# A change to a kernel

A Trainium2 kernel in raw Bass. Each change is traced through the code before it is run; then its result is given, and at the end why.

## The inputs

From the reference program:

~~~python
kernel_name = 'mk_adj_resnorm_d2_adj_r2_fa58e3'
~~~

The reference program's inputs, by name, type and shape:

~~~text
x: float32 [128, 128, 128]
adj: float32 [128, 128]
L0_gnn_Wg0: float32 [128, 128]
L0_gnn_bg0: float32 [128]
L0_gnn_Wg1: float32 [128, 128]
L0_gnn_bg1: float32 [128]
L0_gnn_Wih: float32 [4, 512, 128]
L0_gnn_Whh: float32 [4, 512, 128]
L0_gnn_bih: float32 [4, 512]
L0_gnn_bhh: float32 [4, 512]
L1_gnn_W1: float32 [256, 128]
L1_gnn_b1: float32 [256]
L1_gnn_g1: float32 [256]
L1_gnn_be1: float32 [256]
L1_gnn_W2: float32 [128, 256]
L1_gnn_b2: float32 [128]
L1_gnn_g2: float32 [128]
L1_gnn_be2: float32 [128]
~~~

## The kernel

This version passes the check below. Parts that the changes do not touch are left out, as marked.

~~~python
import math
from contextlib import ExitStack
import numpy as np
import concourse.bass as bass
from concourse import mybir
F32 = mybir.dt.float32
F16 = mybir.dt.float16
F32R = mybir.dt.float32r
ALU = mybir.AluOpType
ACT = mybir.ActivationFunctionType
P = 128
BANK = 512
EPS = 1e-5
GB = 8
SKIPS = (2, 3, 4)
W_SCALE = 2.0 ** 6
A_SCALE = 2.0 ** 4
H_SCALE = 2.0 ** 14
GATES_FIRST = ("i", "g", "o")
GATES_NEXT = ("i", "g", "f", "o")
GATE_AT = {"i": 0, "f": 1, "g": 2, "o": 3}
LSTM_JOBS = [("lstm", 1, c) for c in range(2)] + [("lstm", p, k) for p in SKIPS for k in range(p)]
def gates_of(job):
    return GATES_FIRST if job[1] == 1 or job[2] == 0 else GATES_NEXT
def columns_of(job):
    return BANK if job[1] == 1 else GB * (P // job[1])
def matmul_us(columns, passes):
    return passes * (columns / 2.4 + 2.5) / 1e3
ROUNDED_US = 0.235
MIX_US = 2 * matmul_us(2 * P + 7, 1)
WIDE_US = 2 * matmul_us(2 * BANK, 1)
def vector_us(columns, rate=1):
    return (77 + columns / rate) / 960 - 0.01
def scalar_us(columns, pointers):
    return (51 + 93 * pointers + columns / 1.2) / 1e3
FRONT_PAIRED = 3
BACK_WIDE = 2
def front_stage(paired=False):
    ops, bank_free = [], None
    for stage, parts, before in (("mix0", 4, None), ("lin0", 1, "mix0"), ("lin1", 4, "lin0"), ("mix1", 4, "lin1")):
        for n in range(2):
            after = [(before, "out", n)] if before else []
            after += [bank_free] if bank_free and not paired else []
            for i in range(parts):
                ops.append(("PE", (stage, "product", n, i), MIX_US if parts == 4 else WIDE_US,
                            after if i == 0 else []))
            after = [(stage, "product", n, parts - 1)]
            if stage == "lin0":
                ops.append(("DVE", (stage, "biased", n), vector_us(BANK), after))
                after = [(stage, "biased", n)]
            ops.append(("DVE", (stage, "out", n), vector_us(BANK), after) if stage == "lin1" else
                       ("ACT", (stage, "out", n), scalar_us(BANK, 0) + (0.04 if stage == "lin0" else 0), after))
            if stage == "mix1":
                ops.append(("DVE", (stage, "low", n), vector_us(BANK), [(stage, "out", n)]))
            bank_free = (stage, {"lin0": "biased", "mix1": "low"}.get(stage, "out"), n)
    return ops
BANK_OF = {"i": 0, "g": 1, "f": 2, "o": 0}
def bank_of(job, gate):
    return 2 if gate == "o" and gates_of(job) == GATES_FIRST else BANK_OF[gate]
def bank_reader(job, gate):
    return [n for n in gates_of(job) if bank_of(job, n) == BANK_OF[gate]][-1]
def lstm_stage():
    ops, prev = [], None
    for job in LSTM_JOBS:
        n = columns_of(job)
        gates = gates_of(job)
        if job[1] == 1:
            for gate in gates:
                after = [("mix1", "low", job[2])] if gate == "i" else []
                after += [(prev, "act", gate)] if job[2] == 1 else []
                ops.append(("PE", (job, "gate", gate), 3 * ROUNDED_US, after))
        elif job[2] == 0:
            for gate in gates:
                ops.append(("PE", (job, "gate", gate), matmul_us(n, 3), [(prev, "low")]))
        else:
            for gate in "igf":
                ops.append(("PE", (job, "input", gate), matmul_us(n, 3), [(prev, "act", bank_reader(prev, gate))]))
            for gate in "ig":
                ops.append(("PE", (job, "high", gate), matmul_us(n, 2), [(prev, "high")]))
            for gate in "ig":
                ops.append(("PE", (job, "gate", gate), matmul_us(n, 1), [(prev, "low")]))
            ops.append(("PE", (job, "gate", "f"), matmul_us(n, 3), []))
            ops.append(("PE", (job, "input", "o"), matmul_us(n, 3), [(job, "act", "i")]))
            ops.append(("PE", (job, "gate", "o"), matmul_us(n, 3), []))
        for gate in gates:
            after = [(LSTM_JOBS[0], "hidden")] if gate == "o" and job == LSTM_JOBS[1] else []
            ops.append(("ACT", (job, "act", gate), scalar_us(n, 1), [(job, "gate", gate)] + after))
            if gate == "g":
                ops.append(("DVE", (job, "new"), vector_us(n), [(job, "act", "g")]))
            if gate == "f":
                ops.append(("DVE", (job, "kept"), vector_us(n), [(job, "act", "f")]))
                ops.append(("DVE", (job, "cell"), vector_us(n), [(job, "kept")]))
        ops.append(("ACT", (job, "tanh"), scalar_us(n, 0) + 0.04, [(job, "cell" if "f" in gates else "new")]))
        ops.append(("DVE", (job, "hidden"), vector_us(n), [(job, "tanh")]))
        ops.append(("DVE", (job, "high"), vector_us(n, 2), [(job, "hidden")]))
        ops.append(("DVE", (job, "low"), vector_us(n), [(job, "high")]))
        prev = job
    return ops
def back_stage(wide=False):
    ops = []
    for n in range(2):
        for i in range(2):
            after = [("back", "residual", 0)] if n and not wide else [(LSTM_JOBS[-1], "low")]
            ops.append(("PE", ("back", "tokens", n, i), matmul_us(P + 12, 4), after if i == 0 else []))
        ops.append(("DVE", ("back", "residual", n), vector_us(BANK), [("back", "tokens", n, 1)]))
    for n in range(2):
        ops.append(("DVE", ("back", "stats", n), 0.81, [("back", "residual", n)]))
    for n in range(3):
        ops.append(("DVE", ("back", "moments", n), (0.25, 0.15, 0.08)[n],
                    [("back", "moments", n - 1) if n else ("back", "stats", 1)]))
    ops.append(("POOL", ("back", "rstd"), 1.62, [("back", "moments", 2)]))
    for n in range(2):
        ops.append(("DVE", ("back", "normed", n), 1.02, [("back", "rstd")]))
    for n in range(2):
        for i in range(4):
            after = [("back", "normed", n)] + ([("back", "mixed_low", 0)] if n and not wide else [])
            ops.append(("PE", ("back", "mix", n, i), MIX_US, after if i == 0 else []))
        ops.append(("ACT", ("back", "mixed", n), scalar_us(BANK, 0), [("back", "mix", n, 3)]))
        ops.append(("DVE", ("back", "mixed_low", n), vector_us(BANK), [("back", "mixed", n)]))
    for n in range(4):
        after = ("back", "mixed_low", min(n, 1)) if wide else ("back", "z_stats", n - 1) if n else ("back", "mixed_low", 1)
        ops.append(("PE", ("back", "z", n), matmul_us(BANK, 3), [after]))
        ops.append(("ACT", ("back", "z_stored", n), scalar_us(BANK, 1), [("back", "z", n)]))
        ops.append(("DVE", ("back", "z_stats", n), vector_us(BANK), [("back", "z_stored", n)]))
    return ops
# ... lines 126 to 140 left out
def count_signals():
    total, at = {}, {}
    for _, op, _, _ in front_stage() + lstm_stage() + back_stage():
        name = signal_of(op)
        if name:
            total[name] = total.get(name, 0) + 1
            at[op] = total[name]
    return total, at
EARLIER = {
# ... lines 150 to 159 left out
SIGNAL_US = {"PE": {"ACT": 0.21, "DVE": 0.2, "PE": 4.0}, "ACT": {"PE": 0.29, "DVE": 0.16},
             "DVE": {"PE": 0.18, "DVE": 0.13, "ACT": 0.13, "POOL": 0.16}, "POOL": {"DVE": 0.2}}
AHEAD = {("DVE", "odd"): 0.1, ("DVE", "even"): 0.1, ("DVE", "front"): 0.3, ("DVE", "back"): -0.15,
         ("ACT", "back"): 0.4}
AHEAD_KIND = {("ACT", "mix0", "out"): 0.75, ("ACT", "lin0", "out"): -0.05, ("ACT", "lstm", 3): 0.05,
              ("ACT", "back", "z_stored"): -0.15, ("DVE", "back", "residual"): 0.1, ("DVE", "back", "stats"): 0.05}
AHEAD_LAST = {("back", 3): 0.15, ("front", 1): 0.1, ("back", 1): -0.2, ("front", 0): -0.05, ("odd", 0): -0.05}
AHEAD_OP = {
# ... lines 168 to 279 left out
def ahead(engine, stream, op, from_last):
    kind = op[0][0:2] if isinstance(op[0], tuple) else op[0:2]
    return (AHEAD_OP.get((engine, stream, op), 0) + AHEAD.get((engine, stream), 0) + AHEAD_KIND.get((engine, *kind), 0)
            + AHEAD_LAST.get((stream, from_last), 0))
def plan_order(halves):
    streams = {"front": (lambda q: front_stage(q < FRONT_PAIRED), range(halves)),
               "even": (lambda q: lstm_stage(), range(0, halves, 2)),
               "odd": (lambda q: lstm_stage(), range(1, halves, 2)),
               "back": (lambda q: back_stage(q >= halves - BACK_WIDE), range(halves))}
    rank = {"front": 0, "back": 1, "even": 2, "odd": 2}
    engines = ("PE", "ACT", "DVE", "POOL")
    queue = {(s, e): [(q, *o[1:]) for q in qs for o in stage(q) if o[0] == e]
             for s, (stage, qs) in streams.items() for e in engines}
    at = dict.fromkeys(queue, 0)
    done, free, order = {}, dict.fromkeys(engines, 0.0), {e: [] for e in engines}
# ... lines 295 to 318 left out
def cut_order(halves):
    order = plan_order(halves)
    cuts = [t for t, q, op in order["PE"] if op == ("mix0", "product", 0, 0) and q % 2 == 0]
    chunks = {e: [[(q - 2 * k, op) for t, q, op in ops
                   if (k == 0 or t >= cuts[k]) and (k + 1 == len(cuts) or t < cuts[k + 1])]
                  for k in range(len(cuts))] for e, ops in order.items()}
    runs = [(k0, k1) for k0 in range(1, len(cuts)) for k1 in range(k0 + 1, len(cuts))
            if all(c[k] == c[k0] for c in chunks.values() for k in range(k0, k1))
            and all(q + 2 * k0 >= by for c in chunks.values() for q, op in c[k0] for by, _ in EARLIER.get(op, ()))]
    return chunks, max(runs, key=lambda r: r[1] - r[0])
def gnn_lstm_kernel(nc, x, adj, adjT, w0, b0_rep, w1, b1_rep, wih1, b_ih, b_hh, wr, gw1, gw2, vec1, vec2, out):
    HALVES = x.shape[0]
    GROUPS = HALVES // 2
    HW = GB * P
    CHUNKS = HALVES * 2
    PER, AT = count_signals()
    CHUNK_OF, (LOOP_FROM, LOOP_TO) = cut_order(HALVES)
    x1_dram = nc.dram_tensor("x1_kept", [HALVES, P, HW], F32, kind="Internal").ap()
    with ExitStack() as ctx:
        def sb(name, shape, dt=F32):
            return ctx.enter_context(nc.sbuf_tensor(name, shape, dt))
        def sem(name):
            return ctx.enter_context(nc.semaphore(name))
        adj_sb = sb("adj_sb", [P, P])
        adjT_sb = sb("adjT_sb", [P, P])
        ahatT = sb("ahatT", [P, P])
        ident = sb("ident", [P, P])
        ident16 = sb("ident16", [P, P], F16)
# ... lines 347 to 356 left out
        gw1_hi = sb("gw1_hi", [P, 2, P], F16)
        gw1_lo = sb("gw1_lo", [P, 2, P], F16)
        gw2_sb = sb("gw2_sb", [P, 2, P])
        v1_sb = sb("v1_sb", [P, 3, 2])
        v2_sb = sb("v2_sb", [P, 3])
        small = sb("small", [P, 16])
        neg_half = sb("neg_half", [P, GB])
        z = sb("z", [P, CHUNKS, 2, BANK])
        z_moments = sb("z_moments", [P, 2, CHUNKS, 6])
        x_front = sb("x_front", [P, 2, BANK])
# ... lines 367 to 371 left out
        def two(name, shape, dt=F32):
            return [sb(f"{name}{h}", shape, dt) for h in range(2)]
        h_hi = two("h_hi", [P, P, GB], F16)
        h_lo = two("h_lo", [P, P, GB], F16)
# ... lines 376 to 381 left out
        rows = rows_sb
        normed = normed_sb
# ... lines 384 to 393 left out
        bn, comb, veps, rstd, mean_rstd = (terms[name] for name, _ in shapes)
        mv = sb("mv", [P, 2, 2])
# ... lines 396 to 398 left out
        gate_bank = [[ctx.enter_context(nc.psum_tensor(f"gate_bank{h}{n}", [P, BANK], F32)) for n in range(3)]
                     for h in range(2)]
        front_bank = ctx.enter_context(nc.psum_tensor("front_bank", [P, BANK], F32))
        back_bank = ctx.enter_context(nc.psum_tensor("back_bank", [P, BANK], F32))
# ... lines 403 to 417 left out
        sem_split = sem("weights_split")
        sem_x = sem("x_front_loaded")
        sem_xb = sem("x_back_loaded")
        sem_kept = sem("x1_kept")
        lstm_signals = ("gates_full", "gate_ready", "tanh_cell", "cell_part", "hidden_part")
        S = {name: [sem(f"{name}{h}") for h in range(2)] if name in lstm_signals else sem(name) for name in PER}
        sem_bn1 = sem("bn1_step")
        sem_bn1_pow = sem("bn1_pow")
        r_ready = [sem(f"r_ready{h}") for h in range(2)]
        z2_full = [sem(f"z2_full{h}") for h in range(2)]
        z2_kept = [sem(f"z2_kept{h}") for h in range(2)]
        sem_bn2 = sem("bn2_step")
        sem_bn2_pow = sem("bn2_pow")
        y_scaled = [[sem(f"y_scaled{n}{u}") for u in range(4)] for n in range(2)]
        x1_back = sem("x1_back")
        y_full = [sem(f"y_full{u}") for u in range(4)]
        y_mom = [sem(f"y_moments{u}") for u in range(4)]
# ... lines 435 to 439 left out
        def signal(ins, op, h):
            name = signal_of(op)
            ins.then_inc(S[name][h] if name in lstm_signals else S[name], 1)
        def wait(eng, op, g, h):
            name = signal_of(op)
            if name in lstm_signals:
                eng.wait_ge(S[name][h], g * PER[name] + AT[op])
            else:
                eng.wait_ge(S[name], g * (2 * PER[name]) + (h * PER[name] + AT[op]))
        def wait_earlier(eng, op, g, h, by):
            h_then = (h - by) % 2
            g_then = g + (h - by) // 2 if (h - by) // 2 else g
            if not (isinstance(g_then, int) and g_then < 0):
                wait(eng, op, g_then, h_then)
        def loads(g, h, extra=0):
            return g * 32 + (16 * h + 16 + extra)
        def run(eng, engine, emit):
            def chunk(k, at):
                for q, op in CHUNK_OF[engine][at]:
                    emit(op, k + q // 2 if q // 2 else k, q % 2)
            for k in range(LOOP_FROM):
                chunk(k, k)
            with eng.Fori(LOOP_FROM, LOOP_TO) as k:
                chunk(k, LOOP_FROM)
            for k in range(LOOP_TO, len(CHUNK_OF[engine])):
                chunk(k, k)
        def paired(g, h):
            return isinstance(g, int) and 2 * g + h < FRONT_PAIRED
        def wide(g, h):
            return isinstance(g, int) and 2 * g + h >= HALVES - BACK_WIDE
        def agg(n):
            both = rows[:, n, :].bitcast(F16)
            return both[:, 0:BANK], both[:, BANK:2 * BANK]
        def front_to(g, h, n):
            return back_bank if paired(g, h) and n == 1 else front_bank
        def back_to(g, h, n):
            return gate_bank[0][n - 1] if wide(g, h) and n else back_bank
        free_at_start = [z2_kept, y_full, y_norm]
        FIRST_LOADS, LOADS = 4, 8
        STAY_WARM = 20
        TURN = 8
        WARM_UP = 8
        block = ctx.enter_context(nc.Block())
        def scale_z2(eng, n, t, u):
            eng.wait_ge(y_full[u], 2 * t + 1)
            eng.tensor_scalar(scaled[u][:, n, :],
                              z[:, bass.ds(8 * t + (2 * u + n), 1), 0, :].rearrange("p o n -> p (o n)"),
                              small[:, 1:2], small[:, 2:3], ALU.mult, ALU.add).then_inc(y_scaled[n][u], 1)
        def flat(t):
            return t.rearrange("p a n -> p (a n)")
        def half_of(dram, g, h):
            if isinstance(g, int):
                return dram[2 * g + h]
            return dram[bass.ds(2 * g + h, 1)].rearrange("o p n -> p (o n)")
        def x1_at(g, h):
            return z[:, bass.ds(4 * g + 2 * h, 2), 1, :]
        @block.sync
        def _(sp):
            sp.dma_start(adjT_sb[:], adjT).then_inc(sem_adjT, 16)
            sp.dma_start(flat(x_front[:]), x[0]).then_inc(sem_x, 16)
            for dst, src in ((adj_sb[:], adj), (w0_sb[:], w0), (bias0[:], b0_rep),
                             (w1_sb[:], w1)):
                sp.dma_start(dst, src).then_inc(sem_first, 16)
            for dst, src in ((bias1[:], b1_rep), (lstm_bias[:], b_ih), (bhh_sb[:], b_hh), (wih1_stage, wih1),
                             (gw1_stage, gw1), (gw2_sb[:], gw2), (v1_sb[:], vec1), (v2_sb[:], vec2)):
                sp.dma_start(dst, src).then_inc(sem_loaded, 16)
            sp.dma_start(w_stage, wr).then_inc(sem_wr, 16)
            sp.dma_start(flat(rows[:]), x[0]).then_inc(sem_xb, 16)
            def next_front(g, h):
                wait(sp, ("mix0", "product", 1, 3), g, h)
                g_next, h_next = (g, 1) if h == 0 else (g + 1, 0)
                sp.dma_start(flat(x_front[:]), half_of(x, g_next, h_next)).then_inc(sem_x, 16)
            def back(g, h, more=True):
                wait(sp, ("back", "normed", 1), g, h)
                sp.dma_start(half_of(x1_dram, g, h), flat(normed[:])).then_inc(sem_kept, 16)
                if more:
                    wait(sp, ("back", "z", 3), g, h)
                    g_next, h_next = (g, 1) if h == 0 else (g + 1, 0)
                    sp.dma_start(flat(rows[:]), half_of(x, g_next, h_next)).then_inc(sem_xb, 16)
            for q in range(4):
                next_front(q // 2, q % 2)
            back(0, 0)
            with sp.Fori(2, GROUPS - 1) as g:
                next_front(g, 0)
                back(g - 2, 1)
                next_front(g, 1)
                back(g - 1, 0)
            next_front(GROUPS - 1, 0)
            back(GROUPS - 3, 1)
            for q in range(HALVES - 4, HALVES):
                back(q // 2, q % 2, q + 1 < HALVES)
            sp.wait_ge(sem_kept, 16 * HALVES)
            with sp.Fori(0, GROUPS) as g:
                for h in range(2):
                    for c in range(2):
                        sp.wait_ge(z2_full[c], 2 * g + (h + 1))
                    sp.dma_start(x1_at(g, h), half_of(x1_dram, g, h).rearrange("p (a n) -> p a n", a=2)
                                 ).then_inc(x1_back, 16)
            def store(t, u):
                g, h = 2 * t + u // 2, u % 2
                sp.wait_ge(y_norm[u], t + 2)
                sp.dma_start(half_of(out, g, h).rearrange("p (a n) -> p a n", a=2), x1_at(g, h)).then_inc(y_out, 16)
            with sp.Fori(0, HALVES // 4 - 1) as t:
                for u in range(4):
# ... lines 544 to 546 left out
            for n in range(2):
                sp.wait_ge(y_last, n + 1)
                sp.dma_start(out[HALVES - 1][:, n * BANK:(n + 1) * BANK], z[:, CHUNKS - 2 + n, 1, :]
                             ).then_inc(y_out, 16)
            sp.wait_ge(y_out, 16 * (HALVES + 1))
        @block.gpsimd
        def _(pool):
            for pair in free_at_start:
                for s in pair:
                    pool.sem_inc(s, 1)
            nc.gpsimd.memset(ident[:], 0.0).then_inc(sem_ident, 1)
            nc.gpsimd.memset(neg_half[:], -0.5).then_inc(sem_ident, 1)
            pool.wait_ge(sem_ident, 2)
            nc.gpsimd.affine_select(out=ident[:], in_=ident[:], compare_op=ALU.not_equal, fill=1.0, base=0,
                                    pattern=[[-1, P]], channel_multiplier=1).then_inc(sem_ident, 1)
            pool.wait_ge(sem_degree, 4)
            nc.gpsimd.tensor_tensor(small[:, 3:4], small[:, 2:3], neg_half[:, 0:1], ALU.pow).then_inc(sem_setup_pool, 1)
            def emit(op, g, h):
                wait(pool, ("back", "moments", 2), g, h)
                signal(nc.gpsimd.tensor_tensor(rstd[0][:], veps[0][:], neg_half[:], ALU.pow), op, h)
            run(pool, "POOL", emit)
            pool.wait_ge(sem_bn1, 2)
            nc.gpsimd.tensor_tensor(small[:, 6:8], small[:, 4:6], neg_half[:, 0:2], ALU.pow).then_inc(sem_bn1_pow, 1)
            pool.wait_ge(sem_bn2, 2)
            nc.gpsimd.tensor_tensor(small[:, 13:14], small[:, 12:13], neg_half[:, 0:1], ALU.pow).then_inc(sem_bn2_pow, 1)
            pool.wait_ge(sem_bn2, 5)
            for u in range(4):
                scale_z2(pool, 1, 0, u)
            def row_powers(t, u):
                pool.wait_ge(y_mom[u], 4 * t + 4)
                nc.gpsimd.tensor_tensor(rstd[u][:], veps[u][:], neg_half[:], ALU.pow).then_inc(y_rstd[u], 1)
            for t in range(HALVES // 4):
                for u in range(4):
# ... lines 580 to 582 left out
        def window(t, p, k):
            nw = P // p
            return t[:, k:k + p * (nw - 1) + 1:p, :]
        def by_node(t):
            return t.rearrange("p (w b) -> p w b", b=GB)
        @block.tensor
        def _(pe):
            mm = nc.tensor.matmul
            def keep_warm(bank, count):
                for _ in range(count):
                    mm(bank[:], s_hi[0][:, 0:P], s_hi[0][:], start=True, stop=True)
# ... lines 594 to 642 left out
            def back_product(op, g, h):
# ... lines 644 to 646 left out
                if what == "tokens":
                    if (n, op[3]) == (0, 0):
                        wait(pe, (LSTM_JOBS[-1], "low"), g, h)
                        wait_earlier(pe, ("back", "z_stats", 3), g, h, 1)
                        if isinstance(g, int) and (g, h) == (0, 0):
                            wait(pe, ("mix1", "low", 1), (FRONT_PAIRED - 1) // 2, (FRONT_PAIRED - 1) % 2)
                    if (n, op[3]) == (1, 0) and alone:
                        wait(pe, ("back", "residual", 0), g, h)
                    for b in (2 * op[3], 2 * op[3] + 1):
                        to = bank[:, b * P:(b + 1) * P]
                        mm(to, h_hi[h][:, :, 4 * n + b], ident16[:], start=True, stop=False)
                        ins = mm(to, h_lo[h][:, :, 4 * n + b], ident16[:], start=False, stop=True)
                elif what == "mix":
                    i = op[3]
                    if (n, i) == (0, 0) and isinstance(g, int) and (g, h) == (GROUPS - 1, 1):
                        keep_warm(front_bank, STAY_WARM)
                    if i == 0:
                        wait(pe, ("back", "normed", n), g, h)
                        if n == 1 and alone:
                            wait(pe, ("back", "mixed_low", 0), g, h)
                    if i == 0 and n == 0:
                        pe.wait_ge(sem_ahat, 1)
                    ins = mm(bank[:, i * P:(i + 1) * P], normed[:, n, i * P:(i + 1) * P], ahatT[:],
                             start=True, stop=True)
                else:
                    if alone:
                        wait(pe, ("back", "z_stats", n - 1) if n else ("back", "mixed_low", 1), g, h)
                    else:
                        wait(pe, ("back", "mixed_low", min(n, 1)), g, h)
# ... lines 676 to 682 left out
            def lstm_product(op, g, h):
# ... lines 684 to 710 left out
                def high_part(dst, w, v, start):
                    mm(dst, w[0], v[0], start=start, stop=False)
                    mm(dst, w[1], v[0], start=False, stop=False)
# ... lines 714 to 726 left out
                elif what == "high":
                    if gate == "i":
                        wait(pe, (prev, "high"), g, h)
                    high_part(to, w_rec, state, False)
                else:
                    if gate == "i":
                        wait(pe, (prev, "low"), g, h)
                    if gate in "fo":
                        high_part(to, w_rec, state, False)
                    signal(mm(to, w_rec[0], state[1], start=False, stop=True), op, h)
            run(pe, "PE", emit)
            keep_warm(front_bank, STAY_WARM)
            with pe.Fori(0, CHUNKS // TURN) as c:
                for m in range(TURN):
                    h = m % 2
                    pe.wait_ge(z2_kept[h], c * (TURN // 2) + (m // 2 + 1))
                    pe.wait_ge(r_ready[h], c * TURN + (m // 2 * 2 + 2))
                    for j in range(2):
                        last = mm(gate_bank[h][0][:], gw2_sb[:, j, :],
                                  z[:, bass.ds(c * TURN + m, 1), j, :].rearrange("p o n -> p (o n)"),
                                  start=(j == 0), stop=(j == 1))
                    last.then_inc(z2_full[h], 1)
            keep_warm(front_bank, STAY_WARM)
            pe.wait_ge(x1_back, 16 * HALVES)
            with pe.Fori(0, HALVES // 4) as t:
                for u in range(4):
                    pe.wait_ge(y_norm[u], t + 1)
                    for n in range(2):
# ... lines 755 to 759 left out
                        mm(to[:], ident[:], z[:, bass.ds(8 * t + (2 * u + n), 1), 1, :].rearrange("p o n -> p (o n)"),
                           start=False, stop=True, skip_group_check=True).then_inc(y_full[u], 1)
        @block.scalar
        def _(act):
            activation = nc.scalar.activation
            def emit(op, g, h):
# ... lines 766 to 795 left out
                else:
# ... lines 797 to 803 left out
                    else:
                        wait(act, (stage, "product", n, 3), g, h)
                        wait_earlier(act, (LSTM_JOBS[n], "gate", "o"), g, h, 1)
                        ins = activation(h1_hi[:, n, :].rearrange("p (t b) -> p t b", b=4),
                                         front_to(g, h, n)[:].rearrange("p (b t) -> p t b", b=4), ACT.Relu)
                signal(ins, op, h)
            run(act, "ACT", emit)
            wait(act, ("back", "z_stored", 3), GROUPS - 1, 1)
            act.wait_ge(sem_loaded, 16 * LOADS)
            act.wait_ge(sem_bn1, 5)
            with act.Fori(0, CHUNKS // 2) as c:
                for h in range(2):
                    for j in range(2):
                        at = z[:, bass.ds(2 * c + h, 1), j, :].rearrange("p o n -> p (o n)")
                        activation(at, at, ACT.Relu, bias=small[:, 10 + j:11 + j], scale=small[:, 8 + j:9 + j]
                                   ).then_inc(r_ready[h], 1)
            def normed_rows(t, u, last=False):
                act.wait_ge(y_shift[u], t + 1)
                for b in range(GB):
                    at = z[:, bass.ds(8 * t + (2 * u + b // 4), 1), 1, (b % 4) * P:(b % 4 + 1) * P]
                    ins = activation(at.rearrange("p o n -> p (o n)"),
                                     row_bank[u][b // 4][:, (b % 4) * P:(b % 4 + 1) * P], ACT.Identity,
                                     bias=mean_rstd[u][:, b:b + 1], scale=rstd[u][:, b:b + 1])
                    if last and b == 3:
                        ins.then_inc(y_last, 1)
                ins.then_inc(y_last if last else y_norm[u], 1)
            with act.Fori(0, HALVES // 4 - 1) as t:
                for u in range(4):
# ... lines 832 to 835 left out
        def _(dve):
# ... lines 837 to 860 left out
            def over4(t):
                return t[:].unsqueeze(1).broadcast_to([P, 4, P])
            def split_input_weights():
                ve.tensor_copy(wih1_hi[:], wih1_stage).then_inc(sem_wih, 1)
                dve.wait_ge(sem_wih, 1)
                ve.tensor_tensor(wih1_lo[:], wih1_stage, wih1_hi[:].bitcast(F32), ALU.subtract).then_inc(sem_wih, 1)
            def split_weights(s):
                if s == 0:
                    dve.wait_ge(sem_wr, 16)
                ve.tensor_scalar(w_hi[:, s], w_stage[:, s], W_SCALE, None, ALU.mult).then_inc(sem_degree, 1)
                dve.wait_ge(sem_degree, 6 + s)
                for m in range(2):
                    last = ve.scalar_tensor_tensor(out=w_lo[:, s, m, :], in0=w_stage[:, s, m, :], scalar=W_SCALE,
                                                   in1=w_hi[:, s, m, :], op0=ALU.mult, op1=ALU.subtract)
                last.then_inc(sem_split, 1)
            def prepare_back():
                ve.tensor_scalar(gw1_hi[:], gw1_stage, W_SCALE, None, ALU.mult).then_inc(sem_degree, 1)
                dve.wait_ge(sem_degree, 9)
                ve.scalar_tensor_tensor(out=gw1_lo[:], in0=gw1_stage, scalar=W_SCALE, in1=gw1_hi[:], op0=ALU.mult,
                                        op1=ALU.subtract).then_inc(sem_split, 1)
            def scale_ahat():
                dve.wait_ge(sem_setup_pe, 2)
                ve.tensor_scalar(ahatT[:], setup_bank[:, 0:P], small[:, 3:4], A_SCALE, ALU.mult, ALU.mult).then_inc(sem_ahat, 1)
# ... lines 884 to 891 left out
            def emit(op, g, h):
# ... lines 893 to 912 left out
                if isinstance(g, int) and (g, h) == (0, 0) and op in first_half:
                    first_half[op]()
            def row_stats(t, bn_t, n):
                for b in range(4):
                    last = ve.bn_stats(bn_t[:, 4 * n + b, :], t[:, b * P:(b + 1) * P])
                return last
            def row_moments(bn_t, comb_t, veps_t, step):
                mean_e, m2_e, mean_o, m2_o = (bn_t[:, :, n] for n in (1, 2, 4, 5))
                apart, m2, mean = (comb_t[:, n, :] for n in range(3))
                if step == 0:
                    ve.tensor_tensor(apart, mean_e, mean_o, ALU.subtract)
                    ve.scalar_tensor_tensor(out=m2, in0=m2_e, scalar=P * EPS, in1=m2_o, op0=ALU.add, op1=ALU.add)
                    return ve.tensor_tensor(mean, mean_e, mean_o, ALU.add)
                if step == 1:
                    ve.tensor_scalar(mean, mean, 0.5, None, ALU.mult)
                    return ve.scalar_tensor_tensor(out=apart, in0=apart, scalar=0.25, in1=apart, op0=ALU.mult,
                                                   op1=ALU.mult)
                return ve.scalar_tensor_tensor(out=veps_t[:], in0=m2, scalar=1.0 / P, in1=apart, op0=ALU.mult,
                                               op1=ALU.add)
            def normalize(src, dst, comb_t, rstd_t, n):
                for b in range(4 * n, 4 * n + 4):
                    at = slice(b * P, (b + 1) * P)
                    last = ve.tensor_scalar(flat(dst[:])[:, at], flat(src[:])[:, at], comb_t[:, 2, b:b + 1],
                                            rstd_t[:, b:b + 1], ALU.subtract, ALU.mult)
                return last
            def back_rows(op, g, h):
# ... lines 939 to 944 left out
                                                  in1=rows[:, n, :], op0=ALU.mult, op1=ALU.add)
                elif what == "stats":
                    wait(dve, ("back", "residual", n), g, h)
                    ins = row_stats(rows[:, n, :], bn[0], n)
                elif what == "moments":
                    wait(dve, ("back", "moments", n - 1) if n else ("back", "stats", 1), g, h)
                    ins = row_moments(bn[0], comb[0], veps[0], n)
                elif what == "normed":
                    if n == 0:
                        wait(dve, ("back", "rstd"), g, h)
                        if isinstance(g, int):
                            if 2 * g + h > 0:
                                dve.wait_ge(sem_kept, 16 * (2 * g + h))
                        else:
                            dve.wait_ge(sem_kept, loads(g, h, -16))
                    ins = normalize(rows, normed, comb[0], rstd[0], n)
                elif what == "mixed_low":
# ... lines 962 to 964 left out
                else:
                    wait(dve, ("back", "z_stored", n), g, h)
                    at = z_moments[:, n % 2, bass.ds(4 * g + (2 * h + n // 2), 1), :].rearrange("p o s -> p (o s)")
                    ins = ve.bn_stats(at, back_to(g, h, n)[:])
                signal(ins, op, h)
            def lstm_state(op, g, h):
# ... lines 971 to 987 left out
                else:
# ... lines 989 to 1000 left out
                        ins = ve.tensor_copy(hi, f)
                    else:
                        wait(dve, (job, "high"), g, h)
                        ins = ve.tensor_tensor(lo, f, hi, ALU.subtract)
                signal(ins, op, h)
            run(dve, "DVE", emit)
            wait(dve, ("back", "z_stats", 3), GROUPS - 1, 1)
            for j in range(2):
                last = ve.bn_aggr(mv[:, j, :], z_moments[:, j, :, :].rearrange("p c s -> p (c s)"))
            last.then_inc(sem_bn1, 1)
            dve.wait_ge(sem_bn1, 1)
            scale = 1.0 / (W_SCALE * A_SCALE)
            ve.scalar_tensor_tensor(out=small[:, 14:16], in0=mv[:, 0:2, 0], scalar=scale, in1=v1_sb[:, 0, :],
                                    op0=ALU.mult, op1=ALU.add)
            ve.tensor_scalar(small[:, 4:6], mv[:, 0:2, 1], scale ** 2, EPS, ALU.mult, ALU.add).then_inc(sem_bn1, 1)
            dve.wait_ge(sem_bn1_pow, 1)
            ve.tensor_tensor(small[:, 8:10], small[:, 6:8], v1_sb[:, 1, :], ALU.mult).then_inc(sem_bn1, 1)
            dve.wait_ge(sem_bn1, 3)
            ve.tensor_tensor(small[:, 14:16], small[:, 14:16], small[:, 8:10], ALU.mult).then_inc(sem_bn1, 1)
            dve.wait_ge(sem_bn1, 4)
            ve.tensor_tensor(small[:, 10:12], v1_sb[:, 2, :], small[:, 14:16], ALU.subtract).then_inc(sem_bn1, 1)
            with dve.Fori(0, CHUNKS // 2) as c:
                for h in range(2):
                    dve.wait_ge(z2_full[h], c + 1)
                    ve.bn_stats(z_moments[:, 0, bass.ds(2 * c + h, 1), :].rearrange("p o s -> p (o s)"),
                                gate_bank[h][0][:])
                    ve.tensor_scalar(z[:, bass.ds(2 * c + h, 1), 0, :].rearrange("p o n -> p (o n)"),
                                     gate_bank[h][0][:], v2_sb[:, 0:1], None, ALU.add).then_inc(z2_kept[h], 1)
            for h in range(2):
                dve.wait_ge(z2_kept[h], CHUNKS // 2 + 1)
            ve.bn_aggr(mv[:, 0, :], z_moments[:, 0, :, :].rearrange("p c s -> p (c s)")).then_inc(sem_bn2, 1)
            dve.wait_ge(sem_bn2, 1)
            ve.tensor_tensor(small[:, 14:15], mv[:, 0, 0:1], v2_sb[:, 0:1], ALU.add)
            ve.tensor_scalar_add(small[:, 12:13], mv[:, 0, 1:2], EPS).then_inc(sem_bn2, 1)
            dve.wait_ge(sem_bn2_pow, 1)
            ve.tensor_tensor(small[:, 1:2], small[:, 13:14], v2_sb[:, 1:2], ALU.mult).then_inc(sem_bn2, 1)
            dve.wait_ge(sem_bn2, 3)
            ve.tensor_tensor(small[:, 15:16], small[:, 14:15], small[:, 1:2], ALU.mult).then_inc(sem_bn2, 1)
            dve.wait_ge(sem_bn2, 4)
            ve.tensor_tensor(small[:, 2:3], v2_sb[:, 2:3], small[:, 15:16], ALU.subtract).then_inc(sem_bn2, 1)
            def row_terms(t, u, between):
                for n in range(2):
                    dve.wait_ge(y_full[u], 2 * t + n + 2)
                    last = row_stats(row_bank[u][n], bn[u], n)
                last.then_inc(y_mom[u], 1)
                for step in range(3):
                    dve.wait_ge(y_mom[u], 4 * t + step + 1)
                    row_moments(bn[u], comb[u], veps[u], step).then_inc(y_mom[u], 1)
                    between[step]()
            def row_shift(t, u):
                dve.wait_ge(y_rstd[u], t + 1)
                ve.scalar_tensor_tensor(out=mean_rstd[u][:], in0=comb[u][:, 2, :], scalar=-1.0, in1=rstd[u][:],
                                        op0=ALU.mult, op1=ALU.mult).then_inc(y_shift[u], 1)
            def four_rows(t, first, last):
                def nothing():
                    pass
                for u in range(4):
                    scale = nothing if last else lambda: scale_z2(dve, 0, t + 1, u)
                    if u:
                        shift = lambda: row_shift(t, u - 1)
                    else:
                        shift = nothing if first else lambda: row_shift(t - 1, 3)
                    row_terms(t, u, (shift, scale, nothing))
# ... lines 1064 to 1066 left out
            LAST = HALVES // 4 - 1
# ... lines 1068 to 1073 left out
INPUTS = ("x", "adj", "adjT", "w0", "b0_rep", "w1", "b1_rep", "wih1", "b_ih", "b_hh", "wr", "gw1", "gw2",
          "vec1", "vec2")
def kernel(**inputs):
# ... lines 1077 to 1101 left out
    for name in INPUTS:
        arrays[f"in_{name}"] = np.ascontiguousarray(laid[name])
        args.append(nc.dram_tensor(f"in_{name}", arrays[f"in_{name}"].shape, F32, kind="ExternalInput").ap())
    out = nc.dram_tensor("out", (nb // GB, P, GB * P), F32, kind="ExternalOutput").ap()
# ... lines 1106 to 1109 left out
~~~

## The check

Each version is built for the chip and then run in the instruction-level simulator with its race detector on. The run must end, and the outputs must be finite and agree with the reference within bounds. A version can fail by a data race, a semaphore race, a deadlock, NaN or inf, wrong values, a read of memory that it has not written, or a refusal by the build. The simulator fills memory that was never written with NaN and refuses most reads of bytes that still belong to an earlier tile. The race detector takes semaphore waits and drains, with what follows from them, as order. Queue order serves between TensorE's matmuls and transposes, except in the row-tile case below; on another engine it does not order a compute instruction's write after an earlier compute instruction's read, whatever the distance. It also counts as data races, when nothing orders them, two engines on one PSUM bank and 32-partition quadrant, reads included; two matmuls from different row tiles of one tiling mode into one bank and quadrant; and two Pool instructions in which different Q7 cores both read or both write the same 16 partitions, the cores being counted from each operand's start partition. A wait on an engine's compute instruction covers its earlier compute instructions. Most reads of SBUF or PSUM bytes last written under another tensor's name are refused, padding included.

## Change 1, to the kernel above

~~~diff
--- before.py
+++ after.py
@@ -285,7 +285,7 @@
     streams = {"front": (lambda q: front_stage(q < FRONT_PAIRED), range(halves)),
                "even": (lambda q: lstm_stage(), range(0, halves, 2)),
                "odd": (lambda q: lstm_stage(), range(1, halves, 2)),
-               "back": (lambda q: back_stage(q >= halves - BACK_WIDE), range(halves))}
+               "back": (lambda q: back_stage(q >= halves - BACK_WIDE), range(halves - 1))}
     rank = {"front": 0, "back": 1, "even": 2, "odd": 2}
     engines = ("PE", "ACT", "DVE", "POOL")
     queue = {(s, e): [(q, *o[1:]) for q in qs for o in stage(q) if o[0] == e]
@@ -421,8 +421,21 @@
         sem_kept = sem("x1_kept")
         lstm_signals = ("gates_full", "gate_ready", "tanh_cell", "cell_part", "hidden_part")
         S = {name: [sem(f"{name}{h}") for h in range(2)] if name in lstm_signals else sem(name) for name in PER}
+        last_tokens = sem("last_tokens")
+        last_residual = sem("last_residual")
+        last_moments = sem("last_moments")
+        last_rstd = sem("last_rstd")
+        last_normed = sem("last_normed")
+        last_mix = sem("last_mix")
+        last_mixed = sem("last_mixed")
+        last_low = sem("last_mixed_low")
+        last_z = sem("last_z")
+        last_z_stats = sem("last_z_stats")
+        last_z_stored = sem("last_z_stored")
+        early_moments = sem("early_z_moments")
         sem_bn1 = sem("bn1_step")
         sem_bn1_pow = sem("bn1_pow")
+        bn1_mean = sem("bn1_mean")
         r_ready = [sem(f"r_ready{h}") for h in range(2)]
         z2_full = [sem(f"z2_full{h}") for h in range(2)]
         z2_kept = [sem(f"z2_kept{h}") for h in range(2)]
@@ -474,6 +487,9 @@
             return back_bank if paired(g, h) and n == 1 else front_bank
         def back_to(g, h, n):
             return gate_bank[0][n - 1] if wide(g, h) and n else back_bank
+        last_bank = [front_bank, *gate_bank[1]]
+        last_mix_bank = last_bank[0:2]
+        warm_bank = gate_bank[0][2]
         free_at_start = [z2_kept, y_full, y_norm]
         FIRST_LOADS, LOADS = 4, 8
         STAY_WARM = 20
@@ -487,6 +503,8 @@
                               small[:, 1:2], small[:, 2:3], ALU.mult, ALU.add).then_inc(y_scaled[n][u], 1)
         def flat(t):
             return t.rearrange("p a n -> p (a n)")
+        def last_z_bank(n):
+            return last_bank[(0, 2, 1, 3)[n]]
         def half_of(dram, g, h):
             if isinstance(g, int):
                 return dram[2 * g + h]
@@ -526,8 +544,10 @@
                 back(g - 1, 0)
             next_front(GROUPS - 1, 0)
             back(GROUPS - 3, 1)
-            for q in range(HALVES - 4, HALVES):
-                back(q // 2, q % 2, q + 1 < HALVES)
+            for q in range(HALVES - 4, HALVES - 1):
+                back(q // 2, q % 2, q + 2 < HALVES)
+            sp.wait_ge(last_normed, 2)
+            sp.dma_start(x1_dram[HALVES - 1], flat(normed[:])).then_inc(sem_kept, 16)
             sp.wait_ge(sem_kept, 16 * HALVES)
             with sp.Fori(0, GROUPS) as g:
                 for h in range(2):
@@ -565,6 +585,10 @@
                 wait(pool, ("back", "moments", 2), g, h)
                 signal(nc.gpsimd.tensor_tensor(rstd[0][:], veps[0][:], neg_half[:], ALU.pow), op, h)
             run(pool, "POOL", emit)
+            for n in range(2):
+                at = slice(4 * n, 4 * n + 4)
+                pool.wait_ge(last_moments, 4 * n + 4)
+                nc.gpsimd.tensor_tensor(rstd[0][:, at], veps[0][:, at], neg_half[:, at], ALU.pow).then_inc(last_rstd, 1)
             pool.wait_ge(sem_bn1, 2)
             nc.gpsimd.tensor_tensor(small[:, 6:8], small[:, 4:6], neg_half[:, 0:2], ALU.pow).then_inc(sem_bn1_pow, 1)
             pool.wait_ge(sem_bn2, 2)
@@ -658,8 +682,6 @@
                         ins = mm(to, h_lo[h][:, :, 4 * n + b], ident16[:], start=False, stop=True)
                 elif what == "mix":
                     i = op[3]
-                    if (n, i) == (0, 0) and isinstance(g, int) and (g, h) == (GROUPS - 1, 1):
-                        keep_warm(front_bank, STAY_WARM)
                     if i == 0:
                         wait(pe, ("back", "normed", n), g, h)
                         if n == 1 and alone:
@@ -735,13 +757,36 @@
                         high_part(to, w_rec, state, False)
                     signal(mm(to, w_rec[0], state[1], start=False, stop=True), op, h)
             run(pe, "PE", emit)
-            keep_warm(front_bank, STAY_WARM)
+            wait(pe, (LSTM_JOBS[-1], "low"), GROUPS - 1, 1)
+            wait(pe, ("mix1", "low", 1), GROUPS - 1, 1)
+            for n in range(2):
+                for b in range(4):
+                    to = last_mix_bank[n][:, b * P:(b + 1) * P]
+                    mm(to, h_hi[1][:, :, 4 * n + b], ident16[:], start=True, stop=False)
+                    ins = mm(to, h_lo[1][:, :, 4 * n + b], ident16[:], start=False, stop=True)
+                ins.then_inc(last_tokens, 1)
+            wait(pe, ("back", "z_stats", 3), GROUPS - 1, 0)
+            keep_warm(warm_bank, STAY_WARM)
+            for n in range(2):
+                pe.wait_ge(last_normed, n + 1)
+                for i in range(4):
+                    ins = mm(last_mix_bank[n][:, i * P:(i + 1) * P], normed[:, n, i * P:(i + 1) * P], ahatT[:],
+                             start=True, stop=True)
+                ins.then_inc(last_mix, 1)
+            for n in range(4):
+                if n % 2 == 0:
+                    pe.wait_ge(last_low, n // 2 + 1)
+                high, low = agg(n // 2)
+                mm(last_z_bank(n)[:], gw1_hi[:, n % 2, :], high, start=True, stop=False)
+                mm(last_z_bank(n)[:], gw1_lo[:, n % 2, :], high, start=False, stop=False)
+                mm(last_z_bank(n)[:], gw1_hi[:, n % 2, :], low, start=False, stop=True).then_inc(last_z, 1)
+            keep_warm(warm_bank, STAY_WARM)
             with pe.Fori(0, CHUNKS // TURN) as c:
                 for m in range(TURN):
                     h = m % 2
                     pe.wait_ge(z2_kept[h], c * (TURN // 2) + (m // 2 + 1))
-                    pe.wait_ge(r_ready[h], c * TURN + (m // 2 * 2 + 2))
                     for j in range(2):
+                        pe.wait_ge(r_ready[h], c * TURN + (m // 2 * 2 + j + 1))
                         last = mm(gate_bank[h][0][:], gw2_sb[:, j, :],
                                   z[:, bass.ds(c * TURN + m, 1), j, :].rearrange("p o n -> p (o n)"),
                                   start=(j == 0), stop=(j == 1))
@@ -808,9 +853,16 @@
                                          front_to(g, h, n)[:].rearrange("p (b t) -> p t b", b=4), ACT.Relu)
                 signal(ins, op, h)
             run(act, "ACT", emit)
-            wait(act, ("back", "z_stored", 3), GROUPS - 1, 1)
+            for n in range(2):
+                act.wait_ge(last_mix, n + 1)
+                activation(agg(n)[0], last_mix_bank[n][:], ACT.Copy).then_inc(last_mixed, 1)
+            for n in range(4):
+                act.wait_ge(last_z_stats, n + 1)
+                activation(z[:, CHUNKS - 2 + n // 2, n % 2, :], last_z_bank(n)[:], ACT.Identity,
+                           bias=v1_sb[:, 0, n % 2:n % 2 + 1], scale=1.0 / (W_SCALE * A_SCALE)).then_inc(last_z_stored, 1)
+            act.wait_ge(last_z_stored, 4)
             act.wait_ge(sem_loaded, 16 * LOADS)
-            act.wait_ge(sem_bn1, 5)
+            act.wait_ge(sem_bn1, 3)
             with act.Fori(0, CHUNKS // 2) as c:
                 for h in range(2):
                     for j in range(2):
@@ -927,7 +979,7 @@
                     ve.tensor_scalar(mean, mean, 0.5, None, ALU.mult)
                     return ve.scalar_tensor_tensor(out=apart, in0=apart, scalar=0.25, in1=apart, op0=ALU.mult,
                                                    op1=ALU.mult)
-                return ve.scalar_tensor_tensor(out=veps_t[:], in0=m2, scalar=1.0 / P, in1=apart, op0=ALU.mult,
+                return ve.scalar_tensor_tensor(out=veps_t, in0=m2, scalar=1.0 / P, in1=apart, op0=ALU.mult,
                                                op1=ALU.add)
             def normalize(src, dst, comb_t, rstd_t, n):
                 for b in range(4 * n, 4 * n + 4):
@@ -948,7 +1000,7 @@
                     ins = row_stats(rows[:, n, :], bn[0], n)
                 elif what == "moments":
                     wait(dve, ("back", "moments", n - 1) if n else ("back", "stats", 1), g, h)
-                    ins = row_moments(bn[0], comb[0], veps[0], n)
+                    ins = row_moments(bn[0][:], comb[0][:], veps[0][:], n)
                 elif what == "normed":
                     if n == 0:
                         wait(dve, ("back", "rstd"), g, h)
@@ -1004,21 +1056,59 @@
                         ins = ve.tensor_tensor(lo, f, hi, ALU.subtract)
                 signal(ins, op, h)
             run(dve, "DVE", emit)
-            wait(dve, ("back", "z_stats", 3), GROUPS - 1, 1)
+            def early_aggregate(j):
+                ve.bn_aggr(mv[:, j, :], z_moments[:, j, 0:CHUNKS - 2, :].rearrange("p c s -> p (c s)")
+                           ).then_inc(early_moments, 1)
+            wait(dve, ("back", "z_stats", 3), GROUPS - 1, 0)
+            dve.wait_ge(sem_x, 16 * HALVES)
+            for n in range(2):
+                at = slice(4 * n, 4 * n + 4)
+                dve.wait_ge(last_tokens, n + 1)
+                ve.scalar_tensor_tensor(out=rows[:, n, :], in0=last_mix_bank[n][:], scalar=1.0 / H_SCALE,
+                                        in1=x_front[:, n, :], op0=ALU.mult, op1=ALU.add).then_inc(last_residual, 1)
+                dve.wait_ge(last_residual, n + 1)
+                row_stats(rows[:, n, :], bn[0], n).then_inc(last_moments, 1)
+                for step in range(3):
+                    dve.wait_ge(last_moments, 4 * n + step + 1)
+                    row_moments(bn[0][:, at, :], comb[0][:, :, at], veps[0][:, at], step).then_inc(last_moments, 1)
+            dve.wait_ge(sem_kept, 16 * (HALVES - 1))
+            for n in range(2):
+                dve.wait_ge(last_rstd, n + 1)
+                normalize(rows, normed, comb[0], rstd[0], n).then_inc(last_normed, 1)
+            for n in range(2):
+                early_aggregate(n)
+                if n == 1:
+                    dve.wait_ge(early_moments, 2)
+                    ve.memset(z_moments[:, :, CHUNKS - 3, 3:4], BANK * (CHUNKS - 2.0))
+                    ve.tensor_copy(z_moments[:, :, CHUNKS - 3, 4:5], mv[:, :, 0:1])
+                    ve.tensor_scalar(z_moments[:, :, CHUNKS - 3, 5:6], mv[:, :, 1:2], BANK * (CHUNKS - 2.0), None, ALU.mult
+                                     ).then_inc(early_moments, 1)
+                dve.wait_ge(last_mixed, n + 1)
+                high, low = agg(n)
+                ve.tensor_tensor(low, last_mix_bank[n][:], high, ALU.subtract).then_inc(last_low, 1)
+            for n in range(4):
+                dve.wait_ge(last_z, n + 1)
+                ve.bn_stats(z_moments[:, n % 2, CHUNKS - 2 + n // 2, :], last_z_bank(n)[:]).then_inc(last_z_stats, 1)
+            dve.wait_ge(early_moments, 3)
+            dve.wait_ge(last_z_stats, 4)
             for j in range(2):
-                last = ve.bn_aggr(mv[:, j, :], z_moments[:, j, :, :].rearrange("p c s -> p (c s)"))
+                last = ve.bn_aggr(mv[:, j, :], z_moments[:, j, :, :].rearrange("p c s -> p (c s)")[:, 6 * (CHUNKS - 2) - 3:])
             last.then_inc(sem_bn1, 1)
             dve.wait_ge(sem_bn1, 1)
             scale = 1.0 / (W_SCALE * A_SCALE)
-            ve.scalar_tensor_tensor(out=small[:, 14:16], in0=mv[:, 0:2, 0], scalar=scale, in1=v1_sb[:, 0, :],
-                                    op0=ALU.mult, op1=ALU.add)
             ve.tensor_scalar(small[:, 4:6], mv[:, 0:2, 1], scale ** 2, EPS, ALU.mult, ALU.add).then_inc(sem_bn1, 1)
+            ve.scalar_tensor_tensor(out=small[:, 14:16], in0=mv[:, 0:2, 0], scalar=-scale, in1=v1_sb[:, 0, :],
+                                    op0=ALU.mult, op1=ALU.subtract).then_inc(bn1_mean, 1)
+            dve.wait_ge(bn1_mean, 1)
+            ve.tensor_tensor(small[:, 12:14], small[:, 14:16], v1_sb[:, 1, :], ALU.mult).then_inc(bn1_mean, 1)
+            dve.wait_ge(bn1_mean, 2)
             dve.wait_ge(sem_bn1_pow, 1)
-            ve.tensor_tensor(small[:, 8:10], small[:, 6:8], v1_sb[:, 1, :], ALU.mult).then_inc(sem_bn1, 1)
-            dve.wait_ge(sem_bn1, 3)
-            ve.tensor_tensor(small[:, 14:16], small[:, 14:16], small[:, 8:10], ALU.mult).then_inc(sem_bn1, 1)
-            dve.wait_ge(sem_bn1, 4)
-            ve.tensor_tensor(small[:, 10:12], v1_sb[:, 2, :], small[:, 14:16], ALU.subtract).then_inc(sem_bn1, 1)
+            ve.tensor_tensor(small[:, 8:10], small[:, 6:8], v1_sb[:, 1, :], ALU.mult)
+            for j in range(2):
+                last = ve.scalar_tensor_tensor(out=small[:, 10 + j:11 + j], in0=small[:, 12 + j:13 + j],
+                                               scalar=small[:, 6 + j:7 + j], in1=v1_sb[:, 2, j:j + 1],
+                                               op0=ALU.mult, op1=ALU.add)
+            last.then_inc(sem_bn1, 1)
             with dve.Fori(0, CHUNKS // 2) as c:
                 for h in range(2):
                     dve.wait_ge(z2_full[h], c + 1)
@@ -1045,7 +1135,7 @@
                 last.then_inc(y_mom[u], 1)
                 for step in range(3):
                     dve.wait_ge(y_mom[u], 4 * t + step + 1)
-                    row_moments(bn[u], comb[u], veps[u], step).then_inc(y_mom[u], 1)
+                    row_moments(bn[u][:], comb[u][:], veps[u][:], step).then_inc(y_mom[u], 1)
                     between[step]()
             def row_shift(t, u):
                 dve.wait_ge(y_rstd[u], t + 1)
~~~

### Trace

1. Hunks in order.
 - `plan_order`: the "back" stream covers `range(halves - 1)`.
 - 13 new semaphores: `last_*`, `early_moments` and `bn1_mean`.
 - Banks: `last_bank = [front_bank, g10, g11, g12]`, where g1n is `gate_bank[1][n]`. `warm_bank` is `gate_bank[0][2]`.
 - `last_z_bank(n)` gives front, g11, g10, g12.
 - SP: the `rows` load for the last half is dropped, and the last `normed` store waits on `last_normed`.
 - Pool: two half-width powers on `rstd[0]`.
 - PE: warm-up moved, hand-written tokens, mix and z, and a finer `r_ready` wait.
 - ACT: two copies, four z stores, and `sem_bn1` wait 5 becomes 3.
 - DVE: `row_moments` takes APs, the last half is hand-written, early aggregation is added, and the bn1 terms are reordered.

2. Does any printed wait still need the last half's back signals? The ACT wait on `z_stored` and the DVE wait on `z_stats`, both at (GROUPS-1, 1), are gone. Their replacements name (GROUPS-1, 0) or `last_*`. SP's `back` now runs q = HALVES-4 to HALVES-2. `count_signals` counts per half and is untouched. Lines 295 to 318 of `plan_order` are left out; the printed queue builder takes the range as given.

3. SP loads. With `q + 2 < HALVES`, HALVES-4 and HALVES-3 load `rows` for the next half, and HALVES-2 does not. The new residual reads `x_front` instead. `sem_x` receives 1 + 4 + 2(GROUPS-3) + 1 = 2·GROUPS = HALVES loads, so `wait_ge(sem_x, 16 * HALVES)` is exact. The last load is issued by `next_front(GROUPS - 1, 0)` and brings x[HALVES-1], which nothing overwrites before the residual reads it. Both buffers have the same flat layout of x.

4. PE tokens write front_bank and g10. Who read these last? `mix1 low` of the last half reads front_bank after ACT's `out`, and PE waits on it. g10 was read by the last job's i and o activations; the planned chain is tanh, hidden, high, low, with hidden needing the o gate (lines of `lstm_state` are left out), and PE waits for `low`. g11 and g12 fed g and f, which precede `cell` and tanh. These banks are free.

5. Is `rows` free for the residual? DVE waits for `z_stats` 3 of half HALVES-2. That follows `z_stored` 3, which follows PE's z 3, the last reader of `agg`. `bn[0]`, `comb[0]` and `veps[0]` were read before that point as well. DVE reads last_mix_bank[0] at `last_tokens` 1 while PE fills g10, a different bank.

6. `last_moments` by hand. For n=0, stats gives 1 and the steps wait for 1, 2, 3, giving 2, 3, 4. Pool waits for 4. For n=1, stats gives 5, the steps wait for 5, 6, 7, and Pool waits for 8. Columns 0:4 and 4:8 are disjoint in `veps`, `rstd` and `comb`. In `row_moments` the AP [P,4,6] gives [P,4], matching `comb[0][:, n, at]`. Both Pool powers cover all partitions from 0, so each core stays on its own 16.

7. Is `normed` overwritten too early? `sem_kept` reaches 16(HALVES-1) after halves 0 to HALVES-2 are stored, and SP needs no later signal for these, so there is no cycle. PE's reads of the older `normed` precede the `z_stats` wait. The final store waits for `last_normed` 2, and the total 16·HALVES is met.

8. Mix and low. PE mix n waits for `last_normed` n+1, after the residual read of bank n. ACT writes `agg(n)[0]` over rows[:, n] after `last_mix` n+1; normalize n read only that n and had finished. DVE reads the same bank after `last_mixed`, so ACT and DVE do not meet there.

9. z products. z0 goes to front_bank after `last_low` 1, and z1 goes to g11. z2 goes to g10 only after `last_low` 2, hence after DVE's read of g10. z3 goes to g12. Within each bank the order is PE, then DVE `bn_stats` on `last_z` n+1, then ACT on `last_z_stats` n+1. The Trainium skill's PSUM page calls even two readers of one bank and quadrant a collision; that chain keeps them apart. Store indices CHUNKS-2+n//2 and n%2 match `4g + 2h + n//2` for the last half. The original `z_stored` body is left out, but bn1's `scale` and v1_sb[:, 0] agree with the new store.

10. Warm-up writes `gate_bank[0][2]`. Its last use was z 3 of half HALVES-2, read by ACT and DVE and closed by the `z_stats` 3 wait just above. `s_hi[0]` belongs to the finished even stream.

11. Early aggregation. Two `bn_aggr` read slots 0 to CHUNKS-3, then `wait_ge(early_moments, 2)` precedes the overwrite of slot CHUNKS-3, elements 3, 4 and 5. These become count 512·(CHUNKS-2), mean, and variance times count. Is the third field count times variance? `row_moments` adds the two m2 fields and multiplies by 1/P, so yes. The final slice starts at 6(CHUNKS-2)-3 and holds 3+12 = 15 elements, five triplets: one summary and four from the last two chunks. Total count is 512·CHUNKS. The Trainium skill does not say whether an aggregate must take a multiple of six; triplets are the natural unit, so a small risk remains.

12. `mv` is rewritten after `early_moments` 3, which covers the copy and the multiply that read it. The fresh stats are covered by `last_z_stats` 4. The Trainium skill's VectorE page warns that the drain does not protect a same-engine read after write; here each such read has its wait.

13. bn1 terms. small[14:16] = -(mean·scale + b). small[12:14] = that times gamma, after `bn1_mean` 1. small[10+j] = small[12+j]·rstd + beta, after `bn1_mean` 2 and the power. That equals beta - mean·gamma·rstd. `sem_bn1` goes 1, 2, 3. Pool waits for 2 and ACT for 3, and the last increment also covers small[8:10]. The bn2 writes to small[12:15] come after `z2_full`, reached through ACT and PE.

14. `r_ready`: for c=0, m=0 the waits are 1 then 2; for m=7 they are 7 and 8; for c=1, m=0 they are 9 and 10. ACT increments once per j, in order, so each wait matches its slice. g10's first reuse waits for r_ready[1], which ACT raises after `last_z_stored` 4. In the later statistics pass every z_moments[:, 0] slot is rewritten whole, so the planted triplet vanishes before that aggregate.

15. Weighing: no printed line leaves a conflict, a missing count or a cycle. The riskiest new access is the overwrite of slot CHUNKS-3, closed by `dve.wait_ge(early_moments, 2)`, with the 15-element aggregate as its doubt. The forecast is a pass, with remaining risk in the hidden planner lines and that operand length.

Verdict before the run: it passes the check (chance of passing: 84 in 100).

### Result

The version passed the check.

## Why change 1 passed

A near version failed with a data race:

~~~text
RaceCondition: Single-core race (core 0)
READ(z_moments) without proper synchronization with prior op WRITE(z_moments) which is DVE instruction #1498, but this READ is only synchronized with DVE instructions through #1489.
Prior Instruction I-8390 : DVE Memset out=[dt.float32@z_moments_set+177:[[384, 128], [192, 2]]] mode=Const constant=1181745152 
Current Instruction I-8391 : DVE BNStatsAggregate out=[dt.float32@mv_set:[[4, 128], [1, 2]]] in=[dt.float32@z_moments_set:[[384, 128], [1, 180]]]  update:S[early_z_moments]++1
~~~

From that version to this one:

~~~diff
--- before.py
+++ after.py
@@ -1058,6 +1058,4 @@
             run(dve, "DVE", emit)
             def early_aggregate(j):
-                if j == 0:
-                    ve.memset(z_moments[:, :, CHUNKS - 3, 3:4], BANK * (CHUNKS - 2.0))
                 ve.bn_aggr(mv[:, j, :], z_moments[:, j, 0:CHUNKS - 2, :].rearrange("p c s -> p (c s)")
                            ).then_inc(early_moments, 1)
@@ -1082,4 +1080,5 @@
                 if n == 1:
                     dve.wait_ge(early_moments, 2)
+                    ve.memset(z_moments[:, :, CHUNKS - 3, 3:4], BANK * (CHUNKS - 2.0))
                     ve.tensor_copy(z_moments[:, :, CHUNKS - 3, 4:5], mv[:, :, 0:1])
                     ve.tensor_scalar(z_moments[:, :, CHUNKS - 3, 5:6], mv[:, :, 1:2], BANK * (CHUNKS - 2.0), None, ALU.mult
~~~

The easiest place to break is the in-place summary in slot `CHUNKS - 3` of `z_moments`. Both `early_aggregate` calls read slots 0 to `CHUNKS - 3`. The memset, copy and multiply then overwrite elements 3 to 5 of the last of those slots in both planes. All of this runs on DVE, whose queue order does not count as synchronization in the checker. In the passing version `dve.wait_ge(early_moments, 2)` stands ahead of all three writes. `dve.wait_ge(early_moments, 3)` and `dve.wait_ge(last_z_stats, 4)` then stand ahead of the final 15-element aggregate.

The near version put `ve.memset(z_moments[:, :, CHUNKS - 3, 3:4], ...)` inside `early_aggregate` for `j == 0`, directly before `bn_aggr` with no wait between. The message names that pair: Memset I-8390 writes at offset 177, and BNStatsAggregate I-8391 reads 180 elements. The read is synchronized with DVE only through #1489, while the write is #1498. Offset 177 is 6·29 + 3, so `CHUNKS` is 32 and the write lies inside the read.

Even if ordered, that placement would feed the count 15360 into the early aggregate (not run). The rule deciding the race comes from the message and the check. The Trainium skill's VectorE page also says the drain does not make a same-engine read after write safe.

The trace in hindsight. The forecast was right. Step 11 decided it: the wait for `early_moments` 2 precedes the overwrite. Step 12 covers the reads that follow. Recounted with `CHUNKS` = 32: 180 elements aggregated early, summary count 512·30 = 15360, final slice from 177 to 192, which is 15 elements, total count 512·32. The load count of step 3, 1 + 4 + 2(GROUPS-3) + 1 = HALVES, holds, as do the `last_moments` values 4 and 8 and the `r_ready` waits 9 and 10. The pass settles, for build and simulator, the doubt about the 15-element operand; the chip is not run. Steps 2 and 4 rested partly on left-out lines of `plan_order` and `lstm_state`, and step 9 inferred the store from `scale`.

To carry over. When a change overwrites part of a statistics buffer in place between two aggregates on VectorE, check for a semaphore wait both between the earlier read and the overwrite and between the overwrite and the later read. Check also that no overwritten field enters the earlier aggregate.
